# A change to a kernel

A Trainium2 kernel in raw Bass. Each change is traced through the code before it is run; then its result is given, and at the end why.

## The inputs

From the reference program:

~~~python
kernel_name = 'mk_macaron_d2_jaxref_r8_3252b5'
~~~

The reference program's inputs, by name, type and shape:

~~~text
L0_attn_x: float32 [16, 256, 128]
L0_attn_w_qkv: float32 [384, 128]
L0_attn_w_gated: float32 [128, 128]
L0_attn_w_proj: float32 [128, 128]
L0_attn_gn_weight: float32 [128]
L0_attn_gn_bias: float32 [128]
L0_ffn_rW1: float32 [128, 512]
L0_ffn_rb1: float32 [512]
L0_ffn_rW2: float32 [512, 512]
L0_ffn_rb2: float32 [512]
L0_ffn_rW3: float32 [512, 8]
L0_ffn_rb3: float32 [8]
L0_ffn_eW1: float32 [8, 128, 512]
L0_ffn_eb1: float32 [8, 512]
L0_ffn_eW2: float32 [8, 512, 128]
L0_ffn_eb2: float32 [8, 128]
L1_attn_w_qkv: float32 [384, 128]
L1_attn_w_proj: float32 [128, 128]
L1_attn_b_proj: float32 [128]
L1_ffn_wq: float32 [128, 128]
L1_ffn_wk: float32 [128, 128]
L1_ffn_wv: float32 [128, 128]
L1_ffn_wp: float32 [128, 128]
L1_ffn_wo: float32 [128, 128]
L1_ffn_ln1_g: float32 [128]
L1_ffn_ln1_b: float32 [128]
L1_ffn_ln2_g: float32 [128]
L1_ffn_ln2_b: float32 [128]
L1_ffn_sel_w: float32 [128, 32]
L1_ffn_keys: float32 [32, 128, 128]
L1_ffn_values: float32 [32, 128, 128]
~~~

## The kernel

This version passes the check below. Parts that the changes do not touch are left out, as marked.

~~~python
from contextlib import ExitStack
import numpy as np
import concourse.bass as bass
from concourse import mybir
F32 = mybir.dt.float32
F32R = mybir.dt.float32r
BF16 = mybir.dt.bfloat16
U32 = mybir.dt.uint32
ALU = mybir.AluOpType
ACT = mybir.ActivationFunctionType
AX = mybir.AxisListType
P = 128
B, T, C = 16, 256, 128
# ... lines 14 to 21 left out
ROWS = 96
# ... lines 23 to 34 left out
class Pool_:
# ... lines 36 to 38 left out
    def clear(self):
        if self.sems:
            self.nc.clear_and_free_semaphores(self.sems)
            self.nc.all_engine_barrier()
    def sb(self, name, shape, dt=F32):
        return self.ctx.enter_context(self.nc.sbuf_tensor(f"{self.tag}_{name}", shape, dt))
    def ps(self, name, shape, dt=F32):
        return self.ctx.enter_context(self.nc.psum_tensor(f"{self.tag}_{name}", shape, dt))
    def sem(self, name):
        self.sems.append(self.nc.alloc_semaphore(f"{self.tag}_{name}"))
        return self.sems[-1]
def steps(eng, first, last, step, lead=1, trail=1):
    s = first
    while s < first + lead or (last - trail - s + 1) % 2:
        step((s, s % 2))
        s += 1
    pairs = (last - trail - s + 1) // 2
    base = s
    with eng.Fori(0, pairs) as p:
        for q in (0, 1):
            step((p * 2 + (base + q), (base + q) % 2), inner=True)
    for s in range(base + 2 * pairs, last + 1):
        step((s, s % 2))
def is_first(s, at=0):
    return isinstance(s, int) and s == at
def within(s, first, last):
    return not isinstance(s, int) or first <= s <= last
def before(item, n=1):
    return (item[0] - n, (item[1] + n) % 2)
def after(item):
    return (item[0] + 1, (item[1] + 1) % 2)
def routed_ffn(nc, tag, x_sb, k, w):
    G, GT, NB = B // 2, 4, 4
    S = E0 * CAP
    SW, NW = 2 * CAP, E0 // 2
    XW = NB * CAP
    W = GT * P
    HR, KR = 4, 3
    x_g = x_sb[:, :, :].rearrange("p (g t) c -> p g t c", t=GT)
    with ExitStack() as ctx:
        a = Pool_(nc, ctx, tag)
        xn = a.sb("xn", [P, 2, GT, C])
        stats, mv = a.sb("stats", [P, GT, 6]), a.sb("mv", [P, GT, 2])
        veps, rstd = a.sb("veps", [P, GT]), a.sb("rstd", [P, GT])
        xt = a.sb("xt", [P, W])
        xt_hi, xt_lo = a.sb("xt_hi", [P, W], F32R), a.sb("xt_lo", [P, W], F32R)
        h1 = a.sb("h1", [P, KH, W])
        h1_hi, h1_lo = a.sb("h1_hi", [P, KH, W], F32R), a.sb("h1_lo", [P, KH, W], F32R)
        h2 = a.sb("h2", [P, KH, W])
        lp = a.sb("lp", [P, W])
        lg, ex, sc = [a.sb(n, [P, GT, E0]) for n in ("lg", "ex", "sc")]
        top, den = a.sb("top", [P, GT]), a.sb("den", [P, GT])
        best, best_at = a.sb("best", [P, GT, 8]), a.sb("best_at", [P, GT, 8], U32)
        best_f = a.sb("best_f", [P, GT, 2])
        eq = a.sb("eq", [P, GT, 2, E0])
        mask = a.sb("mask", [P, GT, E0], BF16)
        off, pos = a.sb("off", [P, GT, E0]), a.sb("pos", [P, GT, E0])
        d = a.sb("d", [P, GT * E0, CAP])
# ... lines 97 to 105 stand in the diff
            route, given, expert, closed = s < G, 0 <= group < G, 2 <= s < G + 2, s >= 4 and s % 2 == 0
            if s == 0:
                orders["ra"].append(("x", 0))
            if given:
                orders["rv"].append(("count", group))
            if route:
                orders["ra"] += [("h1", (s, 0)), ("h1", (s, 2)), ("h2", (s, 0)), ("h2", (s, 2)), ("partial", s)]
                orders["rv"] += [("h1", (s, 1)), ("h1", (s, 3)), ("h2", (s, 1)), ("h2", (s, 3)), ("logits", s)]
                if s < G - 1:
                    orders["ra"].append(("x", s + 1))
            for ring, half in (("ea", 0), ("ev", 1)):
                into = orders[ring]
                if given and group % 2:
                    into.append(("slots", (group, half)))
                if closed:
                    into += [("eos", (q - 1, half)), ("eos", (q - 1, 2 + half))]
                for n in range(4):
                    if expert:
                        into.append(("hidden", (q, e + n)))
                    if closed and half and n % 2:
                        into.append(("back", (q - 1, n // 2)))
                if given and group % 2 == 0:
                    into.append(("slots", (group, half)))
                if expert:
                    into.append(("out", (q, e // 2 + half)))
                if given:
                    into += [("weights", (group, half)), ("weights", (group, 2 + half))]
        def ring(name):
            taken = a.sem(f"{name}_taken")
            names = {item for item, _ in orders[name]}
            return Bench(a.ps(name, [P, 2, 512]), a.sem(f"{name}_filled"), {item: taken for item in names}, orders[name])
# ... lines 137 to 145 stand in the diff
        @block.sync
        def _(sp):
            if w.load is not None:
                w.load(sp)
                w.load_positions(sp)
        @block.tensor
        def _(pe):
            def turn_x(g):
                ra.free(pe, "x", g)
                pe.wait_ge(xn_ready, (g + 1) * GT)
                for t in range(GT):
                    mm = nc.tensor.transpose(ra.bank("x", g)[:, t * P:(t + 1) * P], xn[:, g % 2, t, :], k.ident)
                mm.then_inc(ra.filled, 1)
            def split_product(out, pairs):
                for j, ((w_hi, w_lo), (v_hi, v_lo)) in enumerate(pairs):
                    nc.tensor.matmul(out, w_hi, v_hi, start=(j == 0), stop=False)
                    nc.tensor.matmul(out, w_hi, v_lo, start=False, stop=False)
                    mm = nc.tensor.matmul(out, w_lo, v_hi, start=False, stop=(j == len(pairs) - 1))
                return mm
            def layer1(g, m):
                if m == 0:
                    pe.wait_ge(xt_ready, g + 1)
                    if g == 0:
                        pe.wait_ge(w.router_lo_ready, 2)
                ROUTE[m].free(pe, "h1", (g, m))
                chunk = slice(m * P, (m + 1) * P)
                split_product(ROUTE[m].bank("h1", (g, m)), [((w.rw1_hi[:, chunk], w.rw1_lo[:, chunk]),
                                                             (xt_hi[:, :], xt_lo[:, :]))]).then_inc(ROUTE[m].filled, 1)
            def layer2(g, m):
                if m == 0:
                    pe.wait_ge(h1_ready, (g + 1) * KH)
                ROUTE[m].free(pe, "h2", (g, m))
                chunk = slice(m * P, (m + 1) * P)
                split_product(ROUTE[m].bank("h2", (g, m)), [((w.rw2_hi[:, j, chunk], w.rw2_lo[:, j, chunk]),
                                                             (h1_hi[:, j, :], h1_lo[:, j, :])) for j in range(KH)])\
                    .then_inc(ROUTE[m].filled, 1)
            def partial(g):
                ra.free(pe, "partial", g)
                if g == 0:
                    pe.wait_ge(w.rw3_ready, 1)
                for m in range(KH):
                    ROUTE[m].done(pe, "h2", (g, m))
                for j in range(KH):
                    mm = nc.tensor.matmul(ra.bank("partial", g)[j * 32:(j + 1) * 32, :], w.rw3[:, j, :], h2[:, j, :],
                                          start=True, stop=True)
                mm.then_inc(ra.filled, 1)
            def logits(g):
                rv.free(pe, "logits", g)
                ra.done(pe, "partial", g)
                for t in range(GT):
                    mm = nc.tensor.matmul(rv.bank("logits", g)[:, t * E0:(t + 1) * E0], lp[:, t * P:(t + 1) * P], k.gather,
                                          start=True, stop=True)
                mm.then_inc(rv.filled, 1)
            def count(g):
                rv.free(pe, "count", g)
                pe.wait_ge(mask_step, g + 1)
                for t in range(GT):
                    out = rv.bank("count", g)[:, t * E0:(t + 1) * E0]
# ... lines 204 to 207 left out
            def slots(g):
                pe.wait_ge(d_ready, g + 1)
                for b in range(2):
                    EXPERT[b].free(pe, "slots", (g, b))
                    for t in range(TT):
                        u = b * TT + t
                        mm = nc.tensor.matmul(EXPERT[b].bank("slots", (g, b))[:, 0:S], xn[:, g % 2, u, :],
                                              d[:, u * E0:(u + 1) * E0, :], start=(t == 0), stop=(t == TT - 1))
                    mm.then_inc(EXPERT[b].filled, 1)
            def hidden(q, e):
                if e == 0:
                    for b in range(2):
                        EXPERT[b].done(pe, "slots", (2 * q + 1, b))
                for half in range(2):
                    EXPERT[half].free(pe, "hidden", (q, e))
                    for n in range(2):
                        j = 2 * half + n
                        mm = nc.tensor.matmul(EXPERT[half].bank("hidden", (q, e))[:, n * XW:(n + 1) * XW],
                                              w.ew1[:, e, j * P:(j + 1) * P], xd[:, e, :, :], start=True, stop=True)
                    mm.then_inc(EXPERT[half].filled, 1)
            def output(q, e):
                home, pair = EXPERT[e // 2 % 2], (q, e // 2)
                if e % 2 == 0:
                    home.free(pe, "out", pair)
                for half in range(2):
                    EXPERT[half].done(pe, "hidden", (q, e))
# ... lines 234 to 238 left out
            def turn_weights(g):
                pe.wait_ge(g_ready, g + 1)
                for t in range(GT):
                    EXPERT[t % 2].free(pe, "weights", (g, t))
                    for v in range(NW):
                        mm = nc.tensor.transpose(EXPERT[t % 2].bank("weights", (g, t))[0:SW, v * P:(v + 1) * P],
                                                 d[:, t * E0 + 2 * v:t * E0 + 2 * v + 2, :], k.ident)
                    mm.then_inc(EXPERT[t % 2].filled, 1)
            def turn_slots(q):
                ea.done(pe, "out", (q, 2))
                ev.done(pe, "out", (q, 3))
                for b in range(NB):
                    EXPERT[b % 2].free(pe, "eos", (q, b))
                    for v in range(NW):
                        mm = nc.tensor.transpose(EXPERT[b % 2].bank("eos", (q, b))[0:SW, v * P:(v + 1) * P],
                                                 eot[:, b, 2 * v:2 * v + 2, :], k.ident)
                    mm.then_inc(EXPERT[b % 2].filled, 1)
            def back(q, half):
                g = 2 * q + half
                ev.free(pe, "back", (q, half))
                for b in range(2):
                    EXPERT[b].done(pe, "eos", (q, 2 * half + b))
                ea.done(pe, "weights", (g, 2))
                ev.done(pe, "weights", (g, 3))
                for t in range(GT):
                    for v in range(NW):
                        mm = nc.tensor.matmul(ev.bank("back", (q, half))[:, t * P:(t + 1) * P], gts[g % KR][:, t, v, :],
                                              eos[:, 2 * half + t // TT, v, :], start=(v == 0), stop=(v == NW - 1))
                mm.then_inc(ev.filled, 1)
            pe.wait_ge(k.loaded, k.loaded_count)
            for s in range(G + 3):
                group, q, e = s - 1, (s - 2) // 2, 4 * (s % 2)
                route, given, expert, closed = s < G, 0 <= group < G, 2 <= s < G + 2, s >= 4 and s % 2 == 0
# ... lines 272 to 289 left out
                if closed:
                    back(q - 1, 0)
# ... lines 292 to 296 left out
                if closed:
                    back(q - 1, 1)
# ... lines 299 to 313 left out
                if s < G - 1:
# ... lines 315 to 320 left out
        def _(act):
# ... lines 322 to 356 left out
            def output(q, p):
                ea.full(act, "out", (q, p))
                if q and p == 0:
                    ev.full(act, "eos", (q - 1, 3))
                for n in range(2):
                    e = 2 * p + n
                    last = nc.scalar.activation(eot[:, :, e, :], ea.bank("out", (q, p))[:, n * XW:(n + 1) * XW]
                                                .rearrange("p (b s) -> p b s", b=NB), ACT.Identity, bias=w.eb2[:, e:e + 1])
                last.then_inc(ea_taken, 1)
            def take_weights(g, t):
                ea.full(act, "weights", (g, t))
                if g >= KR:
                    ev.full(act, "back", ((g - KR) // 2, (g - KR) % 2))
                nc.scalar.activation(gts[g % KR][0:SW, t, :, :].rearrange("p v c -> p (v c)"), ea.bank("weights", (g, t))[0:SW, :],
                                     ACT.Copy).then_inc(ea_taken, 1)
            def take_slots(q, b):
                ea.full(act, "eos", (q, b))
                if q:
                    ev.full(act, "back", (q - 1, 1))
                nc.scalar.activation(eos[0:SW, b, :, :].rearrange("p v c -> p (v c)"), ea.bank("eos", (q, b))[0:SW, :], ACT.Copy)\
# ... lines 377 to 384 left out
            for s in range(G + 3):
                group, q, e = s - 1, (s - 2) // 2, 4 * (s % 2)
                route, given, expert, closed = s < G, 0 <= group < G, 2 <= s < G + 2, s >= 4 and s % 2 == 0
                if s == 0:
                    take_x(0)
                if s == 1:
                    act.wait_ge(padded, 1 + KR)
# ... lines 392 to 415 left out
                if s < G - 1:
# ... lines 417 to 423 left out
        def _(dve):
            def ln_measure(g):
# ... lines 426 to 430 left out
                nc.vector.memset(k.idle, 0.0)
# ... lines 432 to 434 left out
            def ln_apply(g):
                dve.wait_ge(ln_rstd, g + 1)
                if g >= 2:
                    EXPERT[1].full(dve, "slots", (g - 2, 1))
# ... lines 439 to 461 left out
            def softmax_divide(g):
# ... lines 463 to 466 left out
                if g:
                    dve.wait_ge(g_ready, g)
# ... lines 469 to 471 left out
            def pick(g):
                dve.wait_ge(sc_ready, g + 1)
                nc.vector.memset(k.idle, 0.0)
# ... lines 475 to 478 left out
                nc.vector.memset(k.idle, 0.0)
# ... lines 480 to 484 left out
            def mark(g):
# ... lines 486 to 491 left out
                nc.vector.tensor_tensor(mask[:, :, :], eq[:, :, 0, :], eq[:, :, 1, :], ALU.add).then_inc(mask_step, 1)
                dve.wait_ge(mask_step, g + 1)
                nc.vector.tensor_scalar(off[:, :, :], mask[:, :, :], -1000.0, 1000.0, ALU.mult, ALU.add)\
                    .then_inc(off_ready, 1)
            def place(g):
                dve.wait_ge(off_ready, g + 1)
# ... lines 498 to 501 left out
                if g:
                    EXPERT[1].full(dve, "weights", (g - 1, 3))
                nc.vector.tensor_tensor(d[:, :, :], k.iota40.unsqueeze(1).to_broadcast([P, GT * E0, CAP]),
                                        pos[:, :, :].rearrange("p t e -> p (t e)").unsqueeze(2)
                                        .to_broadcast([P, GT * E0, CAP]), ALU.is_equal).then_inc(d_ready, 1)
# ... lines 507 to 512 left out
            def hidden(q, e):
                ev.full(dve, "hidden", (q, e))
                for n in range(2):
                    j = 2 + n
                    last = nc.vector.tensor_scalar(hh[:, e % HR, j, :], ev.bank("hidden", (q, e))[:, n * XW:(n + 1) * XW],
                                                   w.eb1[:, e, j:j + 1], 0.0, ALU.add, ALU.max)
                last.then_inc(ev_taken, 1)
            def output(q, p):
                ev.full(dve, "out", (q, p))
                if q and p == 1:
                    ev.full(dve, "eos", (q - 1, 3))
                for n in range(2):
                    e = 2 * p + n
                    last = nc.vector.tensor_scalar(eot[:, :, e, :], ev.bank("out", (q, p))[:, n * XW:(n + 1) * XW]
                                                   .rearrange("p (b s) -> p b s", b=NB), w.eb2[:, e:e + 1], None, ALU.add)
                last.then_inc(ev_taken, 1)
            def take_weights(g, t):
                ev.full(dve, "weights", (g, t))
                if g >= KR:
                    ev.full(dve, "back", ((g - KR) // 2, (g - KR) % 2))
                nc.vector.tensor_copy(gts[g % KR][0:SW, t, :, :].rearrange("p v c -> p (v c)"), ev.bank("weights", (g, t))[0:SW, :])\
                    .then_inc(ev_taken, 1)
            def take_slots(q, b):
                ev.full(dve, "eos", (q, b))
                nc.vector.tensor_copy(eos[0:SW, b, :, :].rearrange("p v c -> p (v c)"), ev.bank("eos", (q, b))[0:SW, :])\
                    .then_inc(ev_taken, 1)
            def residual(q, half):
                ev.full(dve, "back", (q, half))
                xs = x_g[:, 2 * q + half, :, :].rearrange("p t c -> p (t c)")
                nc.vector.scalar_tensor_tensor(xs, ev.bank("back", (q, half)), 0.5, xs, ALU.mult, ALU.add).then_inc(ev_taken, 1)
            dve.wait_ge(k.loaded, k.loaded_count)
            ln_measure(0)
            ln_apply(0)
            for n, tile in enumerate([eos] + gts):
                nc.vector.memset(tile[64:ROWS, :, :, :].rearrange("p b v c -> p (b v c)"), 0.0).then_inc(padded, 1)
            dve.wait_ge(w.router_loaded, w.router_count)
            if w.load is not None:
                for n, (lo, full, hi) in enumerate(((w.rw1_lo[:, :], w.rw1[:, :], w.rw1_hi[:, :]),
                                                    (w.rw2_lo[:, :, :], w.rw2[:, :, :], w.rw2_hi[:, :, :]))):
                    dve.wait_ge(w.router_hi_ready, n + 1)
                    nc.vector.tensor_tensor(lo, full, hi, ALU.subtract).then_inc(w.router_lo_ready, 1)
                nc.vector.memset(w.rw3[:, :, E0:32], 0.0)
                nc.vector.tensor_copy(w.rw3[:, :, 0:E0], w.rw3_in[:, :, :]).then_inc(w.rw3_ready, 1)
            for s in range(G + 3):
                group, q, e = s - 1, (s - 2) // 2, 4 * (s % 2)
                route, given, expert, closed = s < G, 0 <= group < G, 2 <= s < G + 2, s >= 4 and s % 2 == 0
                if given:
                    place(group)
                if route:
                    route_hidden(s, "h1", 1)
                    route_hidden(s, "h1", 3)
                if given and group % 2:
                    slots(group)
                if closed:
                    take_slots(q - 1, 1)
                    take_slots(q - 1, 3)
                if expert:
                    hidden(q, e)
                    hidden(q, e + 1)
                if closed:
                    residual(q - 1, 0)
                if s < G - 1:
                    ln_measure(s + 1)
                if expert:
                    hidden(q, e + 2)
                    hidden(q, e + 3)
                if route:
                    route_hidden(s, "h2", 1)
                if closed:
                    residual(q - 1, 1)
                if given and group % 2 == 0:
                    slots(group)
                if s < G - 1:
                    ln_apply(s + 1)
                if route:
                    route_hidden(s, "h2", 3)
                if expert:
                    output(q, e // 2 + 1)
                if given:
                    take_weights(group, 1)
                    take_weights(group, 3)
                if route:
                    softmax_shift(s)
                    softmax_divide(s)
                    pick(s)
                    mark(s)
                if s == 0:
                    dve.wait_ge(w.experts_loaded, w.experts_count)
                    if w.load is not None:
                        w.split_positions(dve)
        @block.gpsimd
        def _(pool):
            def ln_root(g):
                pool.wait_ge(ln_aggr, g + 1)
                nc.gpsimd.tensor_tensor(veps[:, :], mv[:, :, 1], k.eps[:, 0:GT], ALU.add).then_inc(ln_veps, 1)
                pool.wait_ge(ln_veps, g + 1)
                nc.gpsimd.tensor_tensor(rstd[:, :], veps[:, :], k.minus_half[:, 0:GT], ALU.pow).then_inc(ln_rstd, 1)
            def weigh(g):
                EXPERT[1].full(pool, "slots", (g, 1))
                nc.gpsimd.tensor_tensor(d[:, :, :], d[:, :, :], sc[:, :, :].rearrange("p t e -> p (t e)").unsqueeze(2)
                                        .to_broadcast([P, GT * E0, CAP]), ALU.mult).then_inc(g_ready, 1)
            def rest_of_x(g):
                ra.done(pool, "x", g)
                if g:
                    ROUTE[3].full(pool, "h1", (g - 1, 3))
                nc.gpsimd.tensor_tensor(xt_lo[:, :], xt[:, :], xt_hi[:, :], ALU.subtract).then_inc(xt_ready, 1)
            def rest_of_h1(g, m):
                ROUTE[m].done(pool, "h1", (g, m))
                if g:
                    ROUTE[3].full(pool, "h2", (g - 1, 3))
                nc.gpsimd.tensor_tensor(h1_lo[:, m, :], h1[:, m, :], h1_hi[:, m, :], ALU.subtract).then_inc(h1_ready, 1)
            pool.wait_ge(k.loaded, k.loaded_count)
            ln_root(0)
            rest_of_x(0)
            for s in range(G + 1):
                if s < G:
                    for m in range(KH):
                        rest_of_h1(s, m)
                if s:
                    weigh(s - 1)
# ... lines 633 to 642 stand in the diff
        self.fills = fills
    def _place(self, it, name):
        s, par = it
        present = [n for n, first in self.fills if within(s, first, first + B - 1)]
        if isinstance(s, int):
            n = sum(1 for u in range(s) for _, first in self.fills if within(u, first, first + B - 1))
            return n + present.index(name), n + present.index(name)
        all_, late = len(self.fills), sum(first for _, first in self.fills)
        at = present.index(name)
        return s * all_ - late + at, (par + 4) * all_ - late + at
    def nth(self, it, name):
        return self._place(it, name)[0] + 1
    def bank(self, it, name):
        return self.psum[:, self._place(it, name)[1] % self.banks, :]
    def done(self, it, name):
        return self.nth(it, name) + self.banks
class Pipeline:
    LAST = B + 2
    @staticmethod
    def start(it):
        return it if within(it[0], 0, B - 1) else None
    @staticmethod
    def prepare(it):
        return before(it) if within(it[0], 1, B) else None
    @staticmethod
    def attend(it):
        return before(it, 2) if within(it[0], 2, B + 1) else None
    @staticmethod
    def finish(it):
        return before(it, 3) if within(it[0], 3, B + 2) else None
    @staticmethod
    def run(eng, step):
        steps(eng, 0, Pipeline.LAST, step, lead=3, trail=3)
def heads_of(v):
    def at(vm, par, t):
        whole = vm[:, par, t, :, :]
        return bass.AP(whole.tensor, whole.offset, [list(whole.ap[0]), [C + HD, QUAD], [QUAD * HD, H // QUAD], [1, HD]])
    return at(*v)
STACKED = 16 * 2 * len(RUNS)
def slots_of(part, run, each, n):
    return bass.AP(part.tensor, part.offset, [[each, run], [H * n, HD], [1, H * n]])
USED = 6 * HD
BOUNCED, LANDED = 16 * 6, 16 * 2
def write_slots(sp, parts, scratch, bounced):
    slots = scratch.rearrange("u n c t -> u c n t")
    sp.dma_start(slots[0, :, 0:3, :], parts[:, 0, 0, :].unsqueeze(1).to_broadcast([P, 3, T])).then_inc(bounced, 16)
    sp.dma_start(slots[0, :, 3:5, :], parts[:, 1, 0, :].unsqueeze(1).to_broadcast([P, 2, T])).then_inc(bounced, 16)
    sp.dma_start(slots[0, :, 5:6, :], parts[:, 2:3, 0, :]).then_inc(bounced, 16)
    sp.dma_start(slots[1, :, 0:3, :], parts[:, 0:3, 1, :]).then_inc(bounced, 16)
    sp.dma_start(slots[1, :, 3:5, :], parts[:, 0:2, 1, :]).then_inc(bounced, 16)
    sp.dma_start(slots[1, :, 5:6, :], parts[:, 0:1, 1, :]).then_inc(bounced, 16)
class Bench:
    def __init__(self, psum, filled, emptied, order, banks=2):
        self.psum, self.filled, self.emptied, self.order, self.banks = psum, filled, emptied, order, banks
        self.place = {item: n for n, item in enumerate(order)}
        self.turn = {}
        for n, (name, i) in enumerate(order):
            self.turn[name, i] = 1 + sum(1 for other, _ in order[:n] if emptied[other] is emptied[name])
    def bank(self, name, i):
        return self.psum[:, self.place[name, i] % self.banks, :]
    def full(self, eng, name, i):
        eng.wait_ge(self.filled, self.place[name, i] + 1)
# ... lines 705 to 709 left out
def stack_parts(sp, parts, scratch, qs, ks, parts_ready, bounced, stacked, passed, sr):
    def step(it, inner=False):
# ... lines 712 to 728 left out
        for u, dst in enumerate((qs, ks)):
# ... lines 730 to 733 left out
def retention(nc, tag, x_sb, k, io):
    x_b = x_sb[:, :, :].rearrange("p (b t) c -> p b t c", t=TT)
    NS, DB, AR, SB, VB = 16, 3, 3, 5, 4
    LAST = B + 3
    with ExitStack() as ctx:
        a = Pool_(nc, ctx, tag)
        w0, wp = a.sb("w0", [P, 6, C]), a.sb("wp", [P, C])
# ... lines 741 to 744 left out
        xn, xt = a.sb("xn", [P, TT, C]), a.sb("xt", [P, T])
# ... lines 746 to 748 left out
        qs, ks = k.qs, k.ks
        scratch = nc.dram_tensor(f"{tag}_scratch", (2, 2, 6, P, T), BF16, kind="Internal").ap()
        vm = a.sb("vm", [P, VB, TT, QUAD, C])
# ... lines 752 to 757 left out
        ob = a.sb("ob", [P, TT, C])
# ... lines 759 to 764 left out
        desk_taken, desk_turned = a.sem("desk_taken"), a.sem("desk_turned")
        emptied = {name: desk_taken for name in ("xt", "o", "gm", "v", "gv", "g")}
        emptied.update(q=desk_turned, k=desk_turned)
        desk = Bench(a.ps("desk", [P, 2, 512]), a.sem("desk_filled"), emptied, order)
        (loaded, vm_zero, ln_stats, ln_aggr, ln_veps, ln_rstd, xn_ready, q_ready, k_ready, part0, rest0,
         part1, parts_ready, bounced, stacked, sd_filled, so_filled, masked, copied, av_done, y_stats, y_aggr, dm_ready,
         qv_ready, y_veps, y_rstd, ga_ready, nb_ready, yn_ready, gated_ready, x_done, gnw_ready) = [a.sem(n) for n in (
             "loaded vm_zero ln_stats ln_aggr ln_veps ln_rstd xn_ready q_ready k_ready part0 rest0 "
             "part1 parts_ready bounced stacked sd_filled so_filled masked copied av_done y_stats y_aggr dm_ready "
             "qv_ready y_veps y_rstd ga_ready nb_ready yn_ready gated_ready x_done gnw_ready").split()]
# ... lines 775 to 781 left out
        def _(sp):
            for dst, src in ((w0[:, :, :], io["w0"].rearrange("p (n c) -> p n c", c=C)), (rope[:, :, :], io["rope"]),
# ... lines 784 to 786 left out
            for i in range(B):
# ... lines 788 to 795 left out
                for u, dst in enumerate((qs, ks)):
# ... lines 797 to 800 left out
        def _(pe):
            def scores(i, r, half):
# ... lines 803 to 807 left out
                block_ = slice(half * P, (half + 1) * P)
                for j in range(QUAD):
                    h = j * QUAD + r
                    mm = nc.tensor.matmul(sd[:, n % DB, j, :], ks[:, par, h, block_], qs[:, par, h, block_], start=True,
# ... lines 812 to 818 left out
                for j in range(QUAD):
                    h = j * QUAD + r
                    mm = nc.tensor.matmul(so[:, j, :], ks[:, par, h, 0:P], qs[:, par, h, P:T], start=True, stop=True)
                mm.then_inc(so_filled, 1)
            def values(i, r):
# ... lines 824 to 830 left out
                for j in range(QUAD):
                    q = slice(j * QUAD * HD, (j + 1) * QUAD * HD)
                    nc.tensor.matmul(y_ps[q, i % 2, 0:T], vm[:, i % VB, 0, r, q], att[:, n % AR, j, :],
                                     start=(r == 0), stop=False, skip_group_check=True)
                for j in range(QUAD):
                    q = slice(j * QUAD * HD, (j + 1) * QUAD * HD)
# ... lines 837 to 992 left out
        def _(dve):
            def measure(i):
# ... lines 995 to 999 left out
                nc.vector.memset(k.idle, 0.0)
# ... lines 1001 to 1011 left out
            def small(s, n):
# ... lines 1013 to 1031 left out
                if i is not None:
# ... lines 1033 to 1035 left out
                    nc.vector.memset(k.idle, 0.0)
# ... lines 1037 to 1135 left out
def positions_weights(nc, a, io, w):
    w.selw, w.ln = a.sb("selw", [P, E1]), a.sb("ln", [P, 4])
    w.ws = a.sb("ws", [ROWS, 2, H, C], BF16)
    w.small_loaded, w.small_count = a.sem("small_loaded"), 32
    w.wp_loaded, w.wp_split, w.wp_bounced, w.ws_stacked = [a.sem(n) for n in (
        "wp_loaded", "wp_split", "wp_bounced", "ws_stacked")]
    scratch = nc.dram_tensor("wp_scratch", (6, P, C), BF16, kind="Internal").ap()
    def load(sp):
# ... lines 1144 to 1150 left out
        for first, run in RUNS:
            for u in range(2):
                sp.dma_start(w.ws[first * HD:(first + run) * HD, u, :, :].rearrange("s h f -> s (h f)"),
                             slots_of(scratch[u], run, 2 * P * C, C)).then_inc(w.ws_stacked, 16)
        sp.wait_ge(w.small_loaded, w.small_count)
        sp.wait_ge(w.ws_stacked, STACKED)
    def split(dve):
        dve.wait_ge(w.wp_loaded, 16)
        nc.vector.tensor_copy(w.wp_parts[:, 0, :, :], w.wp[:, :, :]).then_inc(w.wp_split, 1)
        dve.wait_ge(w.wp_split, 1)
        nc.vector.tensor_tensor(w.wp_rest[:, :, :], w.wp[:, :, :], w.wp_parts[:, 0, :, :], ALU.subtract)\
            .then_inc(w.wp_split, 1)
        dve.wait_ge(w.wp_split, 2)
        nc.vector.tensor_copy(w.wp_parts[:, 1, :, :], w.wp_rest[:, :, :]).then_inc(w.wp_split, 1)
        dve.wait_ge(w.wp_split, 3)
        nc.vector.tensor_tensor(w.wp_parts[:, 2, :, :], w.wp_rest[:, :, :], w.wp_parts[:, 1, :, :], ALU.subtract)\
            .then_inc(w.wp_split, 1)
    w.load_positions, w.split_positions = load, split
# ... lines 1169 to 1177 left out
def softmax_attention(nc, tag, x_sb, k, io, w=None, x2t_all=None, gates=None):
    rel = w is not None
    x_b = x_sb[:, :, :].rearrange("p (b t) c -> p b t c", t=TT)
    SB = 2 if rel else 4
# ... lines 1182 to 1184 left out
    with ExitStack() as ctx:
        a = Pool_(nc, ctx, tag)
        wq, wo = a.sb("wq", [P, 3, C]), a.sb("wo", [P, C])
        stats, mv = a.sb("stats", [P, TT, 6]), a.sb("mv", [P, TT, 2])
        veps, rstd = a.sb("veps", [P, TT]), a.sb("rstd", [P, TT])
        xn, xt = a.sb("xn", [P, TT, C]), a.sb("xt", [P, T])
        qk, rest = a.sb("qk", [P, 2, T]), a.sb("rest", [P, 2, T])
        parts = a.sb("parts", [P, 2, 3, 2, T], BF16)
        qs, ks = k.qs, k.ks
        scratch = nc.dram_tensor(f"{tag}_scratch", (2, 2, 6, P, T), BF16, kind="Internal").ap()
        vm = a.sb("vm", [P, 2, TT, QUAD, C])
# ... lines 1196 to 1200 left out
        yn, ob = a.sb("yn", [P, T]), a.sb("ob", [P, TT, C])
        if rel:
            src = a.sb("src", [P, B, TT, C])
# ... lines 1204 to 1207 left out
            s1, x2 = a.sb("s1", [P, TT, C]), ob
# ... lines 1209 to 1216 left out
        else:
            bp = a.sb("bp", [P, C])
        sr = Ring(a.ps("sr", [P, SB, 512]), a.sem("sr_filled"), a.sem("sr_emptied"), NR, SB)
        tr = [Ring(a.ps(f"tr{e}", [P, 1, 512]), a.sem(f"tr{e}_filled"), a.sem(f"tr{e}_emptied"), NR // 2, 1)
              for e in range(2)]
        y_ps = a.ps("y", [P, 512])
        desk = Desk(a.ps("desk", [P, 1, 512]), a.sem("desk_filled"), a.sem("desk_emptied"),
                    [("rz", 3), ("v", 1), ("o", 3)] + ([("x2t", 3), ("sel", 3)] if rel else []) +
                    [("xt", 0), ("qk", 0)], 1)
        if rel:
            ur = Ring(a.ps("ur", [P, 2, 512]), a.sem("ur_filled"), a.sem("ur_emptied"), H, 2)
        names = ("loaded wq_scaled vm_zero ln_stats ln_aggr ln_veps ln_rstd xn_ready part1 rest1 part2 parts_ready "
                 "bounced stacked passed nm_ready av_done rz_ready rz8_ready yn_ready bias_added x_done").split()
        (loaded, wq_scaled, vm_zero, ln_stats, ln_aggr, ln_veps, ln_rstd, xn_ready, part1, rest1, part2, parts_ready,
         bounced, stacked, passed, nm_ready, av_done, rz_ready, rz8_ready, yn_ready, bias_added, x_done) = [
             a.sem(n) for n in names]
        if rel:
            names = ("src_ready src_stats src_aggr src_veps src_rstd pe_split rr_ready rr_hi_ready rr_lo_ready s1_ready s1_stats s1_aggr s1_veps "
                     "s1_rstd x2_ready gate_step gates_ready").split()
            (src_ready, src_stats, src_aggr, src_veps, src_rstd, pe_split, rr_ready, rr_hi_ready, rr_lo_ready, s1_ready, s1_stats, s1_aggr,
             s1_veps, s1_rstd, x2_ready, gate_step, gates_ready) = [a.sem(n) for n in names]
# ... lines 1238 to 1253 left out
        def _(sp):
            sp.dma_start(wq[:, :, :], io["w4" if rel else "w5"].rearrange("p (n c) -> p n c", c=C)).then_inc(loaded, 16)
# ... lines 1256 to 1261 left out
            stack_parts(sp, parts, scratch, qs, ks, parts_ready, bounced, stacked, passed, sr)
        @block.tensor
        def _(pe):
# ... lines 1265 to 1267 left out
            def relate(b, hs):
# ... lines 1269 to 1273 left out
                for u in range(2):
                    mm = nc.tensor.matmul(out[:, u * T:(u + 1) * T], w.ws[:, u, h, :], qs[:, b[1], h, :],
                                          start=True, stop=True)
                mm.then_inc(ur.filled, 1)
            def scores(b, n):
# ... lines 1279 to 1282 left out
                for x in range(2):
                    h = (2 * jj + x) * QUAD + r
                    out = sr.bank(b, n)[:, x * T:(x + 1) * T]
                    mm = nc.tensor.matmul(out, qs[:, b[1], h, t * P:(t + 1) * P], ks[:, b[1], h, :],
                                          start=True, stop=not rel)
                    if rel:
                        at = (slice(None), (n - t + x) % RRS, slice(t * P, (t + 1) * P))
# ... lines 1290 to 1303 left out
            def values(b, r):
# ... lines 1305 to 1308 left out
                for st in range(TT):
                    for j in range(QUAD):
                        q = slice(j * QUAD * HD, (j + 1) * QUAD * HD)
# ... lines 1312 to 1485 left out
        def _(dve):
# ... lines 1487 to 1489 left out
            def measure(i, value, stats_, mv_, stats_sem, aggr_sem):
# ... lines 1491 to 1493 left out
                nc.vector.memset(k.idle, 0.0)
# ... lines 1495 to 1520 left out
            def gate(it, part):
# ... lines 1522 to 1525 left out
                if part == 0:
# ... lines 1527 to 1529 left out
                    nc.vector.memset(k.idle, 0.0)
# ... lines 1531 to 1533 left out
                if part == 1:
                    dve.wait_ge(gate_step, i * 8 + 3)
                    nc.vector.memset(k.idle, 0.0)
# ... lines 1537 to 1558 left out
            def small(it, n):
# ... lines 1560 to 1595 left out
                if b:
# ... lines 1597 to 1600 left out
                    if rel and n == 6:
# ... lines 1602 to 1604 left out
                        nc.vector.memset(k.idle, 0.0)
# ... lines 1606 to 1627 left out
        def _(pool):
# ... lines 1629 to 1643 left out
            def small(it, n):
# ... lines 1645 to 1655 left out
                if e:
# ... lines 1657 to 1659 left out
                    if not rel and n == 7:
                        pool.wait_ge(desk.emptied, desk.done(it, "o"))
                        nc.gpsimd.tensor_tensor(ob[:, :, :], ob[:, :, :], bp[:, :].unsqueeze(1)
                                                .to_broadcast([P, TT, C]), ALU.add).then_inc(bias_added, 1)
# ... lines 1664 to 1684 left out
def mixture(nc, tag, x_sb, k, io, x2t, gates):
    G, GT, HB, RB, GB, SB = 8, 4, 4, 3, 2, 4
    LAG, W = 3, GT * P
    CHUNK, LOADED = 8, 4
    N = G * E1
    with ExitStack() as ctx:
        a = Pool_(nc, ctx, tag)
        full = a.sb("full", [P, SB, CHUNK, P])
# ... lines 1693 to 1704 left out
        (weights_hi, weights_lo, x_hi_ready, x_lo_ready, gturn_done, gt_ready, gt_stored, hr_filled, ht_ready, hi_ready,
         lo_ready, out_done, yt_ready, turn_done, x_done) = [a.sem(n) for n in (
             "weights_hi weights_lo x_hi_ready x_lo_ready gturn_done gt_ready gt_stored hr_filled ht_ready hi_ready "
             "lo_ready out_done yt_ready turn_done x_done").split()]
        fetched = [a.sem(f"fetched{n}") for n in range(SB)]
        gate_in = [a.sem(f"gate_in{n}") for n in range(GB)]
# ... lines 1711 to 1714 left out
        ORDER = {item: n for n, item in enumerate(CHUNKS)}
        @block.sync
        def _(sp):
# ... lines 1718 to 1736 left out
            for q in range(N // LOADED):
# ... lines 1738 to 1740 left out
                if q % (E1 // LOADED) == 5 and q // (E1 // LOADED) < G - 1:
# ... lines 1742 to 1747 left out
        def _(pe):
# ... lines 1749 to 1787 left out
            for n in range(N + LAG):
# ... lines 1789 to 1792 left out
                if n % E1 == 8 and n // E1 < G - 1:
# ... lines 1794 to 1796 left out
            turn_back(G - 1)
        @block.scalar
        def _(act):
# ... lines 1800 to 1821 left out
            for n in range(N):
# ... lines 1823 to 1829 left out
                if e == 12 and g < G - 1:
                    split_x(g + 1)
                if e == 10 and g < G - 1:
# ... lines 1833 to 1835 left out
            take_y(G - 1)
        @block.vector
        def _(dve):
# ... lines 1839 to 1857 left out
                nc.vector.scalar_tensor_tensor(ht[:, n % RB, :], hr[:, n % HB, :], 0.0, gate[:, q % GB, n % LOADED, :],
                                               ALU.max, ALU.mult).then_inc(ht_ready, 1)
                if n % 3 == 0 and n // 3 + 2 < len(CHUNKS):
                    rest_of_weights(n // 3 + 2)
                if e == LAG + 5 and g:
                    residual(g - 1)
            residual(G - 1)
        @block.gpsimd
        def _(pool):
            def rest_of_x(g):
                pool.wait_ge(x_hi_ready, g + 1)
                nc.gpsimd.tensor_tensor(x_lo[:, g % 2, :], x2_g[:, g, :], x_hi[:, g % 2, :], ALU.subtract).then_inc(x_lo_ready, 1)
            rest_of_x(0)
            for n in range(N):
                g, e = n // E1, n % E1
                pool.wait_ge(hi_ready, n + 1)
                if n >= RB:
                    pool.wait_ge(out_done, n - RB + 1)
                nc.gpsimd.tensor_tensor(ht_lo[:, n % RB, :], ht[:, n % RB, :], ht_hi[:, n % RB, :], ALU.subtract)\
                    .then_inc(lo_ready, 1)
                if e == 14 and g < G - 1:
                    rest_of_x(g + 1)
class Constants:
    pass
class Weights:
    pass
def constants(nc, a, cst):
    k = Constants()
    table = a.sb("table", [P, cst.shape[1]])
    bf = a.sb("bf", [P, 2 * P], BF16)
    half = a.sb("half", [P, 16])
    k.idle = a.sb("idle", [P, 1])[:, :]
    k.ident = table[:, 0:P]
    k.iota40 = table[:, 2 * P:2 * P + CAP]
    k.iota8 = table[:, 2 * P + CAP:2 * P + CAP + E0]
    k.iota32 = table[:, 2 * P + CAP + E0:2 * P + CAP + E0 + E1]
    k.gather = table[:, 2 * P + CAP + E0 + E1:2 * P + CAP + 2 * E0 + E1]
    k.tri_bf, k.ones_bf = bf[:, 0:P], bf[:, P:2 * P]
    k.eps, k.minus_half = half[:, 0:8], half[:, 8:16]
    k.table, k.bf, k.half, k.source = table, bf, half, cst
    k.loaded, k.loaded_count = a.sem("loaded"), 5
    k.qs, k.ks = a.sb("qs", [ROWS, 2, H, T], BF16), a.sb("ks", [ROWS, 2, H, T], BF16)
    return k
def load_x(nc, k, x, x_sb, ws):
    with ExitStack() as ctx:
        a = Pool_(nc, ctx, "load")
        x_in, table_in, zeroed = a.sem("x_in"), a.sem("table_in"), a.sem("zeroed")
        block = ctx.enter_context(nc.Block())
        @block.sync
        def _(sp):
            sp.dma_start(k.table[:, :], k.source).then_inc(table_in, 16)
            sp.dma_start(x_sb[:, :, :], x.rearrange("b (t p) c -> p (b t) c", p=P)).then_inc(x_in, 16)
            sp.wait_ge(x_in, 16)
        @block.vector
        def _(dve):
            nc.vector.memset(k.ones_bf, 1.0).then_inc(k.loaded, 1)
            nc.vector.memset(k.eps, EPS).then_inc(k.loaded, 1)
            nc.vector.memset(k.minus_half, -0.5).then_inc(k.loaded, 1)
# ... lines 1916 to 1924 stand in the diff
    with ExitStack() as ctx:
        a = Pool_(nc, ctx, "store")
        stored = a.sem("stored")
        block = ctx.enter_context(nc.Block())
        @block.sync
        def _(sp):
            sp.dma_start(out.rearrange("b (t p) c -> p (b t) c", p=P), x_sb[:, :, :]).then_inc(stored, 16)
            sp.wait_ge(stored, 16)
def layer0_weights(nc, a, io, w):
    w.shared = a.sb("shared", [P, max(HID + KH * HID, 4 * KH * 4 * CAP)])
    w.rw1 = w.shared[:, 0:HID]
    w.rw2 = w.shared[:, HID:HID + KH * HID].rearrange("p (j h) -> p j h", j=KH)
    w.rw3_in, w.rw3, w.rw3_ready = a.sb("rw3_in", [P, KH, E0]), a.sb("rw3", [P, KH, 32]), a.sem("rw3_ready")
    w.rb1, w.rb2, w.rb3 = a.sb("rb1", [P, KH]), a.sb("rb2", [P, KH]), a.sb("rb3", [P, E0])
    w.ew1, w.ew2 = a.sb("ew1", [P, E0, HID]), a.sb("ew2", [P, E0, KH, C])
    w.eb1, w.eb2 = a.sb("eb1", [P, E0, KH]), a.sb("eb2", [P, E0])
    w.rw1_hi, w.rw1_lo = a.sb("rw1_hi", [P, HID], F32R), a.sb("rw1_lo", [P, HID], F32R)
    w.rw2_hi, w.rw2_lo = a.sb("rw2_hi", [P, KH, HID], F32R), a.sb("rw2_lo", [P, KH, HID], F32R)
    w.wp, w.wp_rest = a.sb("wp", [P, 2, C]), a.sb("wp_rest", [P, 2, C])
    w.wp_parts = a.sb("wp_parts", [P, 3, 2, C], BF16)
    w.router_hi_ready, w.router_lo_ready = a.sem("router_hi_ready"), a.sem("router_lo_ready")
    w.router_loaded, w.router_count = a.sem("router_loaded"), 16 * 6
    w.experts_loaded, w.experts_count = a.sem("experts_loaded"), 16 * 4
    def load(sp):
        for dst, src in ((w.rw1, io["rW1"]), (w.rb1[:, :], io["rb1"]), (w.rw2, io["rW2"]),
                         (w.rb2[:, :], io["rb2"]), (w.rw3_in[:, :, :], io["rW3"]),
                         (w.rb3[:, :], io["rb3"].partition_broadcast(P))):
            sp.dma_start(dst, src).then_inc(w.router_loaded, 16)
        for dst, src in ((w.ew1[:, :, :], io["eW1"]), (w.eb1[:, :, :], io["eb1"]), (w.eb2[:, :], io["eb2"]),
                         (w.ew2[:, :, :, :], io["eW2"])):
            sp.dma_start(dst, src).then_inc(w.experts_loaded, 16)
        sp.wait_ge(w.router_loaded, w.router_count)
        sp.wait_ge(w.experts_loaded, w.experts_count)
    w.load = load
    return w
def program(nc, io, stages=(1, 2, 3, 4, 5, 6)):
    with ExitStack() as ctx:
        a = Pool_(nc, ctx, "all")
        x_sb = a.sb("x", [P, B * TT, C])
        k = constants(nc, a, io["cst"])
        w = Weights()
        positions_weights(nc, a, io, w)
        load_x(nc, k, io["x"], x_sb, w.ws)
        with ExitStack() as layer:
            layer0_weights(nc, Pool_(nc, layer, "l0"), io, w)
            if 1 in stages:
                routed_ffn(nc, "f1", x_sb, k, w)
                w.load = None
            if 2 in stages:
                retention(nc, "r2", x_sb, k, io)
            if 3 in stages:
                routed_ffn(nc, "f3", x_sb, k, w)
        if 4 in stages:
            relative_ffn(nc, "f4", x_sb, k, w, io)
        if 5 in stages:
            plain_attention(nc, "a5", x_sb, k, io)
        if 6 in stages:
            relative_ffn(nc, "f6", x_sb, k, w, io)
        store_x(nc, x_sb, io["out"])
def shape_tables():
# ... lines 1985 to 1992 left out
    rope = np.stack([np.cos(freq) * scale, np.sin(freq) * scale * sign, np.cos(freq) / scale,
# ... lines 1994 to 2000 left out
    w = 1.0 / 10000.0 ** (np.arange(0, C, 2) / C)
    ang = w[:, None] * np.arange(T)[None, :]
    pe = np.concatenate([np.sin(ang), np.cos(ang)], 0)
    turn = np.stack([np.tile(np.cos(ang), (2, 1)), np.concatenate([np.sin(ang), -np.sin(ang)], 0)], 1)
    f = lambda v: np.ascontiguousarray(v, np.float32)
    return {"cst": f(cst), "rope": f(rope), "causal": f(causal), "group": f(group), "pe": f(pe), "turn": f(turn)}
def layouts(v):
    v = {n: np.asarray(a) for n, a in v.items()}
    swap = np.arange(C) ^ 1
    dh = np.arange(C).reshape(H, HD).T.reshape(-1)
    qkv0 = v["L0_attn_w_qkv"].reshape(3, C, C)
    qkv1 = v["L1_attn_w_qkv"].reshape(3, C, C)
    col = lambda a: a.reshape(-1, P).T
    out = {
# ... lines 2015 to 2020 left out
        "eW2": v["L0_ffn_eW2"].reshape(E0, KH, P, C).transpose(2, 0, 1, 3), "eb2": v["L0_ffn_eb2"].T,
# ... lines 2022 to 2027 left out
        "wp": np.stack([v["L1_ffn_wp"].T[dh], np.roll(v["L1_ffn_wp"], C // 2, 0).T[dh]], 1),
        "ln": np.stack([v["L1_ffn_ln1_g"], v["L1_ffn_ln1_b"], v["L1_ffn_ln2_g"], v["L1_ffn_ln2_b"]], 1),
# ... lines 2030 to 2033 left out
def kernel(**inputs):
# ... lines 2035 to 2041 left out
    io["out"] = nc.dram_tensor("out", (B, T, C), F32, kind="ExternalOutput").ap()
    program(nc, io)
    return _run(nc, [arrays], core_ids=[0]).results[0]["out"]
~~~

## The check

Each version is built for the chip and then run in the instruction-level simulator with its race detector on. The run must end, and the outputs must be finite and agree with the reference within bounds. A version can fail by a data race, a semaphore race, a deadlock, NaN or inf, wrong values, a read of memory that it has not written, or a refusal by the build. The simulator fills memory that was never written with NaN and refuses most reads of bytes that still belong to an earlier tile. The race detector takes semaphore waits and drains, with what follows from them, as order. Queue order serves between TensorE's matmuls and transposes, except in the row-tile case below; on another engine it does not order a compute instruction's write after an earlier compute instruction's read, whatever the distance. It also counts as data races, when nothing orders them, two engines on one PSUM bank and 32-partition quadrant, reads included; two matmuls from different row tiles of one tiling mode into one bank and quadrant; and two Pool instructions in which different Q7 cores both read or both write the same 16 partitions, the cores being counted from each operand's start partition. A wait on an engine's compute instruction covers its earlier compute instructions. Most reads of SBUF or PSUM bytes last written under another tensor's name are refused, padding included.

## Change 1, to the kernel above

~~~diff
--- before.py
+++ after.py
@@ -97,9 +97,10 @@
         xd = a.sb("xd", [P, E0, NB, CAP])
         hh = w.shared[:, 0:HR * KH * XW].rearrange("p (e j s) -> p e j s", e=HR, j=KH)
         eot = a.sb("eot", [P, NB, E0, CAP])
-        stacks = [tile[:, a_, :, :].rearrange("p h t -> p (h t)").bitcast(F32) for tile in (k.qs, k.ks) for a_ in range(2)]
-        eos = stacks[0].rearrange("p (b v c) -> p b v c", b=NB, v=NW)
-        gts = [tile.rearrange("p (t v c) -> p t v c", t=GT, v=NW) for tile in stacks[1:1 + KR]]
+        idle = [k.qs[:, n, :, :].rearrange("p h t -> p (h t)").bitcast(F32) for n in range(2)]
+        own = a.sb("gts", [ROWS, KR - 1, GT, NW, P])
+        eos = idle[0].rearrange("p (b v c) -> p b v c", b=NB, v=NW)
+        gts = [idle[1].rearrange("p (t v c) -> p t v c", t=GT, v=NW)] + [own[:, n, :, :, :] for n in range(KR - 1)]
         orders = {"ra": [], "rv": [], "ea": [], "ev": []}
         for s in range(G + 3):
             group, q, e = s - 1, (s - 2) // 2, 4 * (s % 2)
@@ -137,9 +138,9 @@
         ra, rv, ea, ev = ring("ra"), ring("rv"), ring("ea"), ring("ev")
         ra_taken, rv_taken, ea_taken, ev_taken = ra.emptied["x"], rv.emptied["h1"], ea.emptied["slots"], ev.emptied["slots"]
         (ln_stats, ln_aggr, ln_veps, ln_rstd, xn_ready, top_ready, lg_ready, ex_ready, den_step, sc_ready, best_step, bestf,
-         mask_step, off_ready, d_ready, g_ready, padded, xt_ready, h1_ready, zeroed) = [a.sem(n) for n in (
+         mask_step, off_ready, d_ready, g_ready, padded, xt_ready, h1_ready) = [a.sem(n) for n in (
              "ln_stats ln_aggr ln_veps ln_rstd xn_ready top_ready lg_ready ex_ready den_step sc_ready best_step bestf "
-             "mask_step off_ready d_ready g_ready padded xt_ready h1_ready zeroed").split()]
+             "mask_step off_ready d_ready g_ready padded xt_ready h1_ready").split()]
         block = ctx.enter_context(nc.Block())
         ROUTE = (ra, rv, ra, rv)
         EXPERT = (ea, ev)
@@ -633,10 +634,6 @@
                 if s < G - 1:
                     ln_root(s + 1)
                     rest_of_x(s + 1)
-            EXPERT[1].full(pool, "back", (G // 2 - 1, 1))
-            for n, (tile, rows) in enumerate([(t, r) for t in (k.qs, k.ks) for r in (slice(32, 64), slice(64, ROWS))]):
-                nc.gpsimd.memset(tile[rows, :, :, :].rearrange("p a h t -> p (a h t)"), 0.0).then_inc(zeroed, 1)
-                pool.wait_ge(zeroed, n + 1)
 class Desk:
     def __init__(self, psum, filled, emptied, fills, banks):
         self.psum, self.filled, self.emptied, self.banks = psum, filled, emptied, banks
@@ -1916,9 +1913,11 @@
             dve.wait_ge(table_in, 16)
             nc.vector.tensor_copy(k.tri_bf, k.table[:, P:2 * P]).then_inc(k.loaded, 1)
             dve.sem_inc(k.loaded, 1)
+            for tile, rows in ((k.ks, slice(32, 64)),):
+                nc.vector.memset(tile[rows, :, :, :].rearrange("p a h t -> p (a h t)"), 0.0)
         @block.gpsimd
         def _(pool):
-            for n, (tile, rows) in enumerate(((ws, slice(32, 64)), (ws, slice(64, ROWS)))):
+            for n, (tile, rows) in enumerate(((ws, slice(32, 64)), (ws, slice(64, ROWS)), (k.ks, slice(64, ROWS)))):
                 nc.gpsimd.memset(tile[rows, :, :, :].rearrange("p a h t -> p (a h t)"), 0.0).then_inc(zeroed, 1)
                 pool.wait_ge(zeroed, n + 1)
 def store_x(nc, x_sb, out):
~~~

### Trace

1. The diff, hunk by hunk.
 - Buffers: `stacks` (four fp32 views over both halves of `k.qs` and `k.ks`) becomes `idle` (two views over `k.qs`) plus a new `own` of `[ROWS, KR - 1, GT, NW, P]` fp32. `eos` stays on half 0 of `k.qs`, `gts[0]` on half 1; `gts[1]` and `gts[2]` move to `own`.
 - Semaphores: `zeroed` leaves the list in `routed_ffn`.
 - Pool tail: the wait on the last `back` and the four memsets of `k.qs` and `k.ks`, rows 32 to 95, go.
 - `load_x`, vector: a memset of `k.ks` rows 32 to 63.
 - `load_x`, Pool: a third memset, `k.ks` rows 64 to 95.

2. Sizes. `values` slices `j * QUAD * HD` over 128 partitions for j below QUAD, and `h = j * QUAD + r`. So QUAD is 4, H is 16 and HD is 8. One half of `k.qs` is 16 * 256 bf16 = 8192 bytes per partition, 2048 fp32. `eos` takes 4 * 4 * 128 = 2048 fp32, and so does `gts[0]`. The views fit.

3. Does `own` fit? It adds 2 * 4 * 4 * 128 * 4 = 16384 bytes per partition.
 - Long-lived tensors, reading E1 as 32, HID as 512 and KH as 4: x 16384, table and small constants about 1960, `qs` and `ks` 32768, `ws` 8192, shared 10240, `ew1` and `ew2` 32768, router splits 20480, position parts 3584, the rest about 1000. That is about 127400.
 - `routed_ffn`: xn 4096, xt group 6144, h1 group 24576, h2 8192, lp 2048, d, xd and eot 15360, small ones about 1450. That is about 61900.
 - With `own` the total is about 205700, against the usable, about 208 KiB, that the Trainium skill gives on its SBUF page. About 7 KiB remains, though some constants are inferred.

4. Are the new `gts` tiles fully written before they are read? `back` reads `gts[g % KR][:, t, v, :]`, 96 rows. `for n, tile in enumerate([eos] + gts)` zeroes rows 64 to 95 of all four tiles, incrementing `padded` four times, and the scalar engine waits `1 + KR` = 4. The weights copies then write `[0:SW]`, with SW = 2 * 40 = 80. Rows 0 to 79 come from the copies and rows 80 to 95 from the memset. Group 0 lands in `k.qs`, group 1 in `own[:, 0]`, group 2 in `own[:, 1]`, group 3 in `k.qs` again, still behind `back` for group g − 3. This is covered.

5. The semaphore removed: `zeroed` in `routed_ffn` had increments and waits only in the deleted Pool tail, so nothing printed is left waiting on it. The deleted `EXPERT[1].full(pool, "back", ...)` ordered only those memsets.

6. `load_x`. The Pool loop now has n = 0, 1, 2, each memset raising `zeroed` by 1 and each followed by a wait for 1, 2, 3. The Pool memsets are therefore ordered. The vector memset covers rows 32 to 63, disjoint from Pool's 64 to 95. It carries no increment, but later increments from the vector engine in `routed_ffn` cover it. The first later user of `k.ks` is the stacking in `retention`, far behind those. Bf16 zeros in SBUF from either engine are legal.

7. Which rows of `qs` and `ks` do later stages read? `scores` in `retention` uses `ks[:, par, h, block_], qs[:, par, h, block_]`: all 96 rows are contracted. `relate` contracts `w.ws[:, u, h, :]` with `qs[:, b[1], h, :]`, again 96 rows.

8. Which rows does the stacking write? `scratch` holds six slots for each of the two operands, `write_slots` fills slots 0:3, 3:5 and 5:6, and `USED = 6 * HD` = 48. The landing DMAs' destinations are in left-out lines, but `LANDED = 16 * 2` fits one DMA each for `qs` and `ks`, and six slots of eight rows hold 48 rows. Rows 48 to 95 are padding.

9. What lies in that padding when `retention` begins?
 - `k.ks`: zeros from `load_x`; `routed_ffn` no longer touches it.
 - `k.qs` rows 80 to 95: zeros, from the `padded` memset.
 - `k.qs` rows 48 to 79, half 0: the last `eos`, copied by `eos[0:SW, b, :, :]`. Half 1: the last `gts[0]`, from group 6.
 
 The deleted tail is what cleared rows 48 to 79 of `k.qs`. No printed line replaces it.

10. Is stale data harmless against zero rows of `ks`? It is only if every stale element is finite. The bytes were written as fp32 through `.bitcast(F32)` and are now read as bf16. The upper half of each word is a plain bf16 of the value. The lower half is the low 16 mantissa bits, whose middle eight bits act as the bf16 exponent. When those eight are all ones, the bf16 is an infinity or a NaN. For ordinary fp32 expert outputs that is about one word in 256.

11. Count in half 0: rows 48 to 79 are 32 rows of 2048 words, 65536 words. They hold expert outputs for slots 8 to 39 of each odd expert, plus bias. With most of them non-zero, about 250 low halves are NaN or infinite. Could copies have rounded them? `ACT.Copy` and `tensor_copy` go fp32 to fp32, and the transposes are fp32, so full mantissas are kept. Half 1 holds one gate weight per filled slot and zeros elsewhere, and adds a few more.

12. Carried forward: in batch 0, `qs[:, 0, h, t]` with an infinite or NaN element in row 48 to 79 meets a zero of `ks`. Infinity times zero and NaN times zero are both NaN, so that column of the score is NaN for every key. Multiplying by a causal mask would not remove it. It goes through `att` and `values` into y and the residual stream. The names agree (`qs` throughout) and the bytes were written, so the read is not refused as one of bytes last written under another tensor's name. After `f3` the same residue meets `relate` and the score matmuls of the next attention.

13. Weighing. Space, padding of `own`, semaphores and the new memsets close. The fault is the missing clearing of `k.qs` rows 48 to 79, where zero `ks` rows are relied on but stale fp32 halves include non-finite bf16. It depends on data, not on schedule, and with so many words it is nearly certain. The landing rows are not printed, which leaves a little doubt. The forecast is NaN arising first in the retention scores.

Verdict before the run: it produces NaN or inf (chance of passing: 6 in 100).

### Result

The version produced NaN or inf.

~~~text
NonfiniteError: all_qs has 33 nan elements, 0.2685546875%
~~~

## Trying a fix

Step 9 found it. The message's 33 elements at 0.2685546875% make 12288, 96 rows by 128 columns: one score operand slice of `all_qs`, which is `k.qs`. The repair clears that padding after the last `back`; `own` has no room for `eos` and `gts[0]` too.

~~~diff
--- before.py
+++ after.py
@@ -143,4 +143,5 @@
              "mask_step off_ready d_ready g_ready padded xt_ready h1_ready").split()]
         block = ctx.enter_context(nc.Block())
+        zeroed = a.sem("zeroed")
         ROUTE = (ra, rv, ra, rv)
         EXPERT = (ea, ev)
@@ -635,4 +636,8 @@
                     ln_root(s + 1)
                     rest_of_x(s + 1)
+            EXPERT[1].full(pool, "back", (G // 2 - 1, 1))
+            for n, rows in enumerate((slice(32, 64), slice(64, ROWS))):
+                nc.gpsimd.memset(k.qs[rows, :, :, :].rearrange("p a h t -> p (a h t)"), 0.0).then_inc(zeroed, 1)
+                pool.wait_ge(zeroed, n + 1)
 class Desk:
     def __init__(self, psum, filled, emptied, fills, banks):
~~~

Both halves of `k.qs`, rows 32 to 95, become zero after the last `back`, in `f1` and again in `f3`; the landing then likely replaces rows 32 to 47. `k.ks` keeps its single clearing in `load_x`. The two memsets raise `zeroed` to 1 and 2, matching the waits, and take no SBUF. The remaining risk is a later fault in the `k.ks` clearing or the moved `gts`, which the NaN may have hidden; both trace as ordered. Chance of passing: 91 in 100.

The patched version passed the check.

The pass confirms that clearing `k.qs` removes the NaN; no chip run was made. It cures the fault, but gives up part of the change: two Pool memsets return per `routed_ffn`. Waiting on the last `back` is more than half 1 needs: `gts[0]` is last read for group 6, by `back(3, 0)`. "`own` has no room" rests on step 3's inferred sizes and was not built. Neither memset was tested alone. The message names no rows: that the NaN lay in rows 48 to 79 comes from steps 8 and 9, and the patch clears more than those rows.

## Why change 1 failed

The deciding rule comes from the code: a matmul that contracts all 96 rows needs padding that is zero in one operand and at least finite in the other, because a zero does not mask NaN or infinity. Before the change, the Pool tail zeroed rows 32 to 95 of both tensors after the last `back`. A chip would likely be harmed, since the stale bytes are really there and NaN times a zero of `k.ks` is NaN; no chip run.

The trace in hindsight. Step 9 decided it, with step 10 supplying the bf16 arithmetic. Step 13 forecast the NaN arising first in the retention scores, while the message finds it already in the operand `all_qs`; that the read belongs to `retention` is likely, not shown. Step 11's estimate recounts: 65536 / 256 = 256 non-finite low halves over 32 slices of 128 columns, about 8 each. The slice in the message holds 33 NaN, about four times that. Which half it lies in and why it holds so many are not shown, and one slice does not refute the one in 256 of steps 10 and 11. Step 8 rested on left-out landing lines; the result fits its 48 rows. Step 3 rested on inferred sizes; the failing and the patched version, both with the 16384 bytes of `own`, built. Whether the NaN would have reached the output was not run, since the run stopped at the operand.

To carry over. When a change drops the clearing of a buffer lent out as scratch and later read whole by a matmul, list the rows the scratch wrote and subtract those the new owner overwrites. The rest must meet zeros in the other operand and must be finite in the type in which it is read; finite fp32 values read as bf16 need not be.
